# A change to a kernel

A Trainium2 kernel in Tile for eight cores. Each change is traced through the code before it is run; then its result is given, and at the end why.

## The inputs

From the reference program:

~~~python
kernel_name = 'mk_adaln_d1_jaxref_r4_bf691c'
~~~

The reference program's inputs, by name, type and shape, before any split over the cores:

~~~text
L0_attn_x: bfloat16 [8, 1024, 256]
L0_attn_ln_w: bfloat16 [256]
L0_attn_ln_b: bfloat16 [256]
L0_attn_in_proj_w: bfloat16 [256, 1312]
L0_attn_conv_w: bfloat16 [768, 4]
L0_attn_conv_b: bfloat16 [768]
L0_attn_dt_bias: bfloat16 [32]
L0_attn_A_log: bfloat16 [32]
L0_attn_D_skip: bfloat16 [32]
L0_attn_rms_w: bfloat16 [512]
L0_attn_out_proj_w: bfloat16 [512, 256]
L0_attn_mlp_w1: bfloat16 [256, 1024]
L0_attn_mlp_b1: bfloat16 [1024]
L0_attn_mlp_w2: bfloat16 [1024, 256]
L0_attn_mlp_b2: bfloat16 [256]
L0_ffn_w1_w: bfloat16 [1024, 256]
L0_ffn_w1_s: bfloat16 [1024]
L0_ffn_w2_w: bfloat16 [1024, 256]
L0_ffn_w2_s: bfloat16 [1024]
L0_ffn_h1_w: bfloat16 [1024, 1024]
L0_ffn_h1_s: bfloat16 [1024]
L0_ffn_h2_w: bfloat16 [1024, 1024]
L0_ffn_h2_s: bfloat16 [1024]
L0_ffn_w3_w: bfloat16 [256, 1024]
L0_ffn_w3_s: bfloat16 [256]
L0_c: bfloat16 [8, 256]
L0_wmod: bfloat16 [256, 1536]
~~~

## The kernel

This version passes the check below.

~~~python
import numpy as np
import ml_dtypes
from concourse import mybir
BF = mybir.dt.bfloat16
F32 = mybir.dt.float32
ACT = mybir.ActivationFunctionType
OP = mybir.AluOpType
G8 = [list(range(8))]
ALL = ("core_a", "core_b", "hbm")
BLK = (1, 2, 2, 2, 1)
NB = len(BLK)
TI = tuple(sum(BLK[:b]) for b in range(NB))
def input_shard_spec():
    return {
        "L0_attn_x": (ALL, None, None),
        "L0_c": (ALL, None),
        "L0_ffn_w1_w": (ALL, None),
        "L0_ffn_w2_w": (ALL, None),
        "L0_ffn_h1_w": (ALL, None),
        "L0_ffn_h2_w": (ALL, None),
        "L0_ffn_w3_w": (ALL, None),
    }
def _consts():
    k = np.arange(128)
    kk, ii = k[:, None], k[None, :]
    half = (kk // 64) == (ii // 64)
    ident = kk == ii
    tri64 = (kk <= ii) & half
    after = kk > ii
    ones = np.ones((128, 128), bool)
    first = np.broadcast_to(kk < 64, (128, 128))
    after1 = (kk > ii) & (kk < 64)
    ind = np.repeat(kk % 8 == np.arange(8)[None, :], 128, axis=1)
    gm = (kk % 64) <= np.arange(64)[None, :]
    c16 = np.concatenate([np.asarray(a, np.float32) for a in
                          (ident, tri64, after, ones, first, after1, ind, gm)], axis=1)
    s = (k // 8) % 4
    negb = -(s % 2).astype(np.float32)
    mv = (s < 2).astype(np.float32)
    c32 = np.stack([negb, mv, 1 - mv, mv - 1, mv], axis=1).astype(np.float32)
    return c16.astype(ml_dtypes.bfloat16), c32
def kernel(tc, ins, outs):
    nc = tc.nc
    out = outs[0]
    x_d = ins["L0_attn_x"]
    cst = tc.alloc_tile_pool(name="cst", bufs=1)
    wk = tc.alloc_tile_pool(name="wk", bufs=2)
    wk1 = tc.alloc_tile_pool(name="wk1", bufs=1)
    pd = tc.alloc_tile_pool(name="pd", bufs=2, space=_psum())
    pf = tc.alloc_tile_pool(name="pf", bufs=3, space=_psum())
    ps = tc.alloc_tile_pool(name="ps", bufs=3, space=_psum())
    def T(shape, dt, name, tag=None):
        return cst.tile(shape, dt, name=name, tag=tag or name)
    def bc(ap, axis, n):
        a = ap.unsqueeze(axis)
        shp = list(a.shape)
        shp[axis] = n
        return a.to_broadcast(shp)
    xs = T([128, 8, 256], BF, "xs")
    xv = x_d[0].rearrange("(i p) d -> p i d", p=128)
    nc.sync.dma_start(xs[:, 0:1, :], xv[:, 0:1, :])
    crow = T([128, 2], BF, "crow")
    nc.scalar.dma_start(crow[:], ins["L0_c"][:, :].rearrange("o (k p) -> p (o k)", p=128))
    wmod = T([128, 2, 1536], BF, "wmod", "x1")
    wmv = ins["L0_wmod"][:, :].rearrange("(k p) n -> p k n", p=128)
    nc.sync.dma_start(wmod[:, :, 0:512], wmv[:, :, 0:512])
    c16n, c32n = _consts()
    c16_d = nc.inline_tensor(c16n, name="c16_const")
    c32_d = nc.inline_tensor(c32n, name="c32_const")
    c16 = T([128, 1856], BF, "c16")
    c32 = T([128, 5], F32, "c32")
    nc.scalar.dma_start(c16[:, 0:768], c16_d[:, 0:768])
    ident = c16[:, 0:128]
    tri64, after, ones, first, after1 = (c16[:, 128 * j:128 * j + 128] for j in range(1, 6))
    ind = c16[:, 768:1792].rearrange("p (h i) -> p h i", h=8)
    gm = c16[:, 1792:1856]
    R_LW, R_LB, R_CB, R_RMS, R_B1, R_S1, R_S2, R_H1, R_H2, R_S3, R_B2 = 0, 2, 4, 10, 14, 22, 30, 38, 46, 54, 56
    nrow = 58
    rows = T([64, 128], BF, "rows")
    def rowload(eng, key, r0, n):
        eng.dma_start(rows[r0:r0 + n, :], ins[key][:].rearrange("(r c) -> r c", c=128))
    def rowb(key, n, name, eng):
        t = T([128, n], BF, name)
        eng.dma_start(t[:], ins[key][:].unsqueeze(0).to_broadcast([128, n]))
        return t
    w_in = T([128, 2, 1312], BF, "w_in")
    w_iv = ins["L0_attn_in_proj_w"][:, :].rearrange("(k p) n -> p k n", p=128)
    nc.sync.dma_start(w_in[:, :, 512:1312], w_iv[:, :, 512:1312])
    rowload(nc.gpsimd, "L0_attn_ln_w", R_LW, 2)
    rowload(nc.gpsimd, "L0_attn_ln_b", R_LB, 2)
    rowload(nc.gpsimd, "L0_attn_conv_b", R_CB, 6)
    dtb = rowb("L0_attn_dt_bias", 32, "dtb", nc.gpsimd)
    alog = rowb("L0_attn_A_log", 32, "alog", nc.gpsimd)
    cwr = T([6, 128, 4], BF, "cwr")
    nc.sync.dma_start(cwr[:], ins["L0_attn_conv_w"][:, :].rearrange("(r c) k -> r c k", c=128))
    nat = T([128, 2, 1024], BF, "nat", "x2")
    nat1 = wk1.tile([128, 2, 256], BF, name="nat1", tag="g2")
    nat3 = wk1.tile([32, 1024], BF, name="nat3", tag="hg")
    nc.sync.dma_start(nat1[:, 0, :], ins["L0_ffn_w1_w"][:, :])
    nc.sync.dma_start(nat1[:, 1, :], ins["L0_ffn_w2_w"][:, :])
    nc.sync.dma_start(nat[:, 0, :], ins["L0_ffn_h1_w"][:, :])
    nc.sync.dma_start(nat[:, 1, :], ins["L0_ffn_h2_w"][:, :])
    nc.sync.dma_start(nat3[:], ins["L0_ffn_w3_w"][:, :])
    nc.sync.dma_start(xs[:, 1:3, :], xv[:, 1:3, :])
    nc.sync.dma_start(c16[:, 768:1856], c16_d[:, 768:1856])
    nc.sync.dma_start(c32[:], c32_d[:, :])
    nc.sync.dma_start(w_in[:, :, 0:512], w_iv[:, :, 0:512])
    dsk = T([4, 8], BF, "dsk")
    nc.sync.dma_start(dsk[:], ins["L0_attn_D_skip"][:].rearrange("(r c) -> r c", c=8))
    rowload(nc.sync, "L0_attn_rms_w", R_RMS, 4)
    for key, r0 in (("L0_attn_mlp_b1", R_B1), ("L0_ffn_w1_s", R_S1),
                    ("L0_ffn_w2_s", R_S2), ("L0_ffn_h1_s", R_H1), ("L0_ffn_h2_s", R_H2)):
        rowload(nc.sync, key, r0, 8)
    rowload(nc.sync, "L0_ffn_w3_s", R_S3, 2)
    rowload(nc.sync, "L0_attn_mlp_b2", R_B2, 2)
    nc.sync.dma_start(wmod[:, :, 512:1536], wmv[:, :, 512:1536])
    wo = T([128, 4, 256], BF, "wo")
    nc.sync.dma_start(wo[:], ins["L0_attn_out_proj_w"][:, :].rearrange("(k p) n -> p k n", p=128))
    m1 = T([128, 2, 1024], BF, "m1")
    nc.sync.dma_start(m1[:], ins["L0_attn_mlp_w1"][:, :].rearrange("(k p) n -> p k n", p=128))
    m2 = T([128, 8, 256], BF, "m2")
    nc.sync.dma_start(m2[:], ins["L0_attn_mlp_w2"][:, :].rearrange("(k p) n -> p k n", p=128))
    nc.sync.dma_start(xs[:, 3:8, :], xv[:, 3:8, :])
    cols = T([128, 64], F32, "cols")
    kcol = T([128, 32], F32, "kcol")
    modb = T([128, 3, 256], BF, "modb")
    gw = T([128, 256], F32, "gw")
    gab2 = T([128, 256], BF, "gab2")
    mcol = T([128, 8], F32, "mcol")
    hres = T([128, 8, 256], BF, "hres")
    xn1 = T([128, 8, 256], BF, "xn1")
    XT = T([128, 2, 1024], BF, "XT")
    dtv = T([128, 8, 32], F32, "dtv")
    dah = T([128, 8, 4, 4, 8], BF, "dah")
    dal = T([128, 8, 4, 4, 8], BF, "dal")
    S = T([128, 512], BF, "S")
    dD = T([128, 4, 128], BF, "dD")
    dC = T([128, 6, 4, 128], BF, "dC")
    Ar = T([128, 32], F32, "Ar")
    cT = T([128, 2], BF, "cT")
    cB = T([128, 2, 128], BF, "cB")
    xpad = []
    for i in range(2):
        t = T([128, 16, 96], BF, f"xpad{i}")
        nc.vector.memset(t[:], 0.0)
        xpad.append(t)
    nh = T([128, 2], F32, "nh")
    nc.vector.memset(nh[:], -0.5)
    def rstd_of(mv, n, name):
        r = wk.tile([128, 2], F32, name=name + "r")
        v = wk.tile([128, 2], F32, name=name + "v")
        nc.gpsimd.tensor_scalar(v[:, 0:n], mv, 1e-5, None, op0=OP.add)
        nc.gpsimd.tensor_tensor(r[:, 0:n], v[:, 0:n], nh[:, 0:n], op=OP.pow)
        return r
    def ln_stats(src, n, name):
        st = wk.tile([128, 2, 6], F32, name=name + "st")
        mv = wk.tile([128, 2, 2], F32, name=name + "mv")
        for i in range(n):
            nc.vector.bn_stats(st[:, i, :], src[:, i, :])
            nc.vector.bn_aggr(mv[:, i, :], st[:, i, :])
        return mv, rstd_of(mv[:, 0:n, 1], n, name)
    def ln_apply(dst, src, n, stats):
        mv, r = stats
        for i in range(n):
            nc.vector.tensor_scalar(dst[:, i, :], src[:, i, :], mv[:, i, 0:1], r[:, i:i + 1],
                                    op0=OP.subtract, op1=OP.mult)
    def layernorm(dst, src, n, name):
        ln_apply(dst, src, n, ln_stats(src, n, name))
    def to_channels(dst, src, n, scale, bias, act=False):
        for k in range(2):
            tp = ps.tile([128, 2, 128], BF, name="tp", tag="sm")
            for i in range(n):
                nc.tensor.transpose(tp[:, i, :], src[:, i, 128 * k:128 * k + 128], ident)
            tv = tp[:, 0:n, :].rearrange("p a b -> p (a b)")
            if act:
                nc.scalar.activation(dst(k), tv, ACT.Identity, scale=scale(k), bias=bias(k))
            else:
                nc.vector.tensor_scalar(dst(k), tv, scale(k), bias(k), op0=OP.mult, op1=OP.add)
    def tap(m, k):
        return kcol[:, 8 + 6 * k + m:9 + 6 * k + m]
    def lnw(k):
        return cols[:, R_LW + k:R_LW + k + 1]
    def lnb(k):
        return cols[:, R_LB + k:R_LB + k + 1]
    def mod_rows(j):
        mp = pf.tile([128, 2, 256], F32, name="mp", tag="ff")
        for kt in range(2):
            nc.tensor.matmul(mp[:].rearrange("p a b -> p (a b)"), lhsT=cB[:, kt, :],
                             rhs=wmod[:, kt, 512 * j:512 * j + 512], start=kt == 0, stop=kt == 1)
        return mp
    def prep0():
        nc.scalar.activation(cT[:], crow[:], ACT.Silu)
        nc.vector.tensor_copy(cB[:], bc(cT[:], 2, 128))
        return mod_rows(0)
    def prep1():
        rps = ps.tile([128, 64], BF, name="rps", tag="sm")
        nc.tensor.transpose(rps[:, 0:10], rows[0:10, :], ident[0:10, 0:10])
        nc.vector.tensor_copy(cols[:, 0:10], rps[:, 0:10])
        kps = ps.tile([128, 64], BF, name="kps", tag="sm")
        for k in range(4):
            nc.tensor.transpose(kps[:, 8 + 6 * k:14 + 6 * k], cwr[:, :, k], ident[0:6, 0:6])
        nc.vector.tensor_copy(kcol[:, 8:32], kps[:, 8:32])
    def taps(ms, put):
        for m in ms:
            for k in range(4):
                put(dC[:, m, k, :], ident, tap(m, k))
    def on_act(o, i, sc):
        nc.scalar.activation(o, i, ACT.Copy, scale=sc)
    def on_dve(o, i, sc):
        nc.vector.tensor_scalar(o, i, sc, None, op0=OP.mult)
    def on_pool(o, i, sc):
        nc.gpsimd.tensor_scalar(o, i, sc, None, op0=OP.mult)
    def prep2():
        rps = ps.tile([128, 64], BF, name="rps", tag="sm")
        nc.tensor.transpose(rps[:, 0:nrow], rows[0:nrow, :], ident[0:nrow, 0:nrow])
        nc.scalar.copy(cols[:, 10:nrow], rps[:, 10:nrow])
        dsk16 = T([4, 8, 16], BF, "dsk16")
        nc.gpsimd.tensor_copy(dsk16[:], bc(dsk[:], 2, 16))
        kps = ps.tile([128, 64], BF, name="kps", tag="sm")
        nc.tensor.transpose(kps[:, 0:4], dsk16[:].rearrange("p a b -> p (a b)"), ident[0:4, 0:4])
        nc.scalar.copy(kcol[:, 0:4], kps[:, 0:4])
        for t in range(4):
            on_act(dD[:, t, :], ident, kcol[:, t:t + 1])
    def prep3():
        mc = ps.tile([128, 4, 2], F32, name="mc", tag="sm")
        for j in range(8):
            for kt in range(2):
                nc.tensor.matmul(mc[:, j // 2, j % 2:j % 2 + 1], lhsT=wmod[:, kt, 512 + 128 * j:640 + 128 * j],
                                 rhs=cT[:, kt:kt + 1], start=kt == 0, stop=kt == 1)
        ms4 = T([128, 4, 2], F32, "ms4")
        nc.scalar.copy(ms4[:], mc[:])
        ve = nc.gpsimd
        ve.tensor_copy(mcol[:, 0:4:2], ms4[:, 1, :])
        ve.tensor_scalar(mcol[:, 4:8:2], ms4[:, 2, :], 1.0, None, op0=OP.add)
        ga, gb = ms4[:, 0:4:3, :], T([128, 2, 2], F32, "gates")
        mg = T([128, 2, 2], F32, "mg")
        ve.tensor_scalar(mg[:], ga, 0.25, -0.25, op0=OP.max, op1=OP.add)
        sg = T([128, 2, 2], F32, "sg")
        ve.tensor_scalar(sg[:], ga, -0.25, None, op0=OP.min)
        ve.tensor_tensor(mg[:], mg[:], sg[:], op=OP.add)
        ve.tensor_scalar(sg[:], ga, 0.0, 0.5, op0=OP.is_ge, op1=OP.mult)
        ve.tensor_tensor(gb[:], mg[:], sg[:], op=OP.add)
        gv = T([128, 4, 2], F32, "gv")
        gh = T([128, 2], BF, "gh")
        ve.tensor_copy(gv[:, 0, :], gb[:, 0, :])
        ve.tensor_tensor(gv[:, 1, :], gb[:, 0, :], cols[:, R_B2:R_B2 + 2], op=OP.mult)
        ve.tensor_tensor(gv[:, 2, :], gb[:, 1, :], cols[:, R_S3:R_S3 + 2], op=OP.mult)
        ve.tensor_copy(gh[:], gv[:, 2, :])
        ve.tensor_tensor(gv[:, 3, :], gv[:, 2, :], gh[:], op=OP.subtract)
        yield
        dg = wk1.tile([128, 4, 2, 128], BF, name="dg", tag="a")
        for v in range(4):
            for k in range(2):
                on_act(dg[:, v, k, :], ident, gv[:, v, k:k + 1])
        br = pf.tile([128, 2, 256], F32, name="br", tag="ff")
        bw = pf.tile([128, 256], F32, name="bw", tag="ff")
        for v in range(2):
            nc.tensor.matmul(br[:, v, :], lhsT=ones, rhs=dg[:, v, :, :].rearrange("p a b -> p (a b)"), start=True, stop=True)
        for v in range(2, 4):
            nc.tensor.matmul(bw[:], lhsT=ones, rhs=dg[:, v, :, :].rearrange("p a b -> p (a b)"), start=v == 2, stop=v == 3)
        nc.scalar.copy(modb[:, 2, :], br[:, 0, :])
        nc.scalar.copy(gab2[:], br[:, 1, :])
        nc.scalar.copy(gw[:], bw[:])
        yield
    mineA = wk1.tile([128, 2, 2, 128], BF, name="mineA", tag="a")
    mineB = T([128, 2, 8, 128], BF, "mineB", "x3")
    mineC = T([128, 8, 32], BF, "mineC")
    gA = T([128, 8, 512], BF, "gA")
    gB1 = T([128, 8, 1024], BF, "gB1")
    gB2 = T([128, 8, 1024], BF, "gB2")
    gC = T([128, 8, 256], BF, "gC")
    def gather(*pairs):
        with tc.collective(replica_groups=G8, shared_outs=[d[:] for d, _ in pairs], sems=len(pairs)) as cc:
            for (dst, src), recv in zip(pairs, cc.sems):
                cc.remote_dma_broadcast_einops(dst[:], src, remote_sem=recv, repeat="R p f -> S p R f")
            for (dst, src), recv in zip(pairs, cc.sems):
                cc.wait_inc(recv, 16, acquire=[dst[:]])
    def weights():
        ta = pf.tile([128, 4, 128], BF, name="ta", tag="ff")
        for w in range(2):
            for k in range(2):
                nc.tensor.transpose(ta[:, 2 * w + k, :], nat1[:, w, 128 * k:128 * k + 128], ident)
        nc.scalar.copy(mineA[:].rearrange("p a b c -> p (a b) c"), ta[:])
        yield
        for w in range(2):
            tb = pf.tile([128, 8, 128], BF, name="tb", tag="ff")
            for k in range(8):
                nc.tensor.transpose(tb[:, k, :], nat[:, w, 128 * k:128 * k + 128], ident)
            nc.scalar.copy(mineB[:, w, :, :], tb[:])
            yield
        tcp = pf.tile([128, 8, 32], BF, name="tcp", tag="ff")
        for k in range(8):
            nc.tensor.transpose(tcp[:, k, :], nat3[:, 128 * k:128 * k + 128], ident[0:32, 0:32])
        nc.scalar.copy(mineC[:], tcp[:])
        gather((gA, mineA[:].rearrange("p a b c -> p (a b c)")),
               (gB1, mineB[:, 0, :, :].rearrange("p b c -> p (b c)")),
               (gB2, mineB[:, 1, :, :].rearrange("p b c -> p (b c)")),
               (gC, mineC[:].rearrange("p b c -> p (b c)")))
    def A1(mt, kt):
        return gA[:, mt, 128 * kt:128 * kt + 128]
    def A2(mt, kt):
        return gA[:, mt, 256 + 128 * kt:256 + 128 * kt + 128]
    w3r = gC[:].rearrange("p r (k o) -> p k r o", k=8)
    EX = [dict() for _ in range(NB)]
    def norms(b):
        n, i0 = BLK[b], TI[b]
        hn = wk.tile([128, 2, 256], BF, name="hn")
        st = ln_stats(xs[:, i0:i0 + n, :], n, "la")
        yield
        ln_apply(hn, xs[:, i0:i0 + n, :], n, st)
        mp = EX[b].pop("mp", None)
        if mp is not None:
            nc.vector.scalar_tensor_tensor(hn[:, 0, :], mp[:, 1, :], 1.0, hn[:, 0, :], op0=OP.add, op1=OP.mult)
            nc.vector.tensor_tensor(hres[:, 0, :], hn[:, 0, :], mp[:, 0, :], op=OP.add)
        else:
            ve = nc.gpsimd if b in (1, 3) else nc.vector
            ve.tensor_tensor(hn[:, 0:n], hn[:, 0:n], bc(modb[:, 1, :], 1, n), op=OP.mult)
            ve.tensor_tensor(hres[:, i0:i0 + n, :], hn[:, 0:n], bc(modb[:, 0, :], 1, n), op=OP.add)
        hm = wk.tile([128, 2, 256], BF, name="hm")
        st = ln_stats(hres[:, i0:i0 + n, :], n, "lb")
        yield
        ln_apply(hm, hres[:, i0:i0 + n, :], n, st)
        if b == 1:
            yield
        to_channels(lambda k: XT[:, k, 128 * i0:128 * (i0 + n)], hm, n, lnw, lnb, act=b in (2, 3))
        if b == 1:
            yield
        dps = ps.tile([128, 2, 32], F32, name="dps", tag="sm")
        for i in range(n):
            for k in range(2):
                nc.tensor.matmul(dps[:, i, :], lhsT=XT[:, k, 128 * (i0 + i):128 * (i0 + i) + 128],
                                 rhs=w_in[:, k, 1280:1312], start=k == 0, stop=k == 1)
        nc.vector.tensor_tensor(dtv[:, i0:i0 + n, :], dps[:, 0:n], bc(dtb[:], 1, n), op=OP.add)
        yield
    def softplus(i0, i1):
        n = i1 - i0
        nc.scalar.activation(dtv[:, i0:i1, :], dtv[:, i0:i1, :], ACT.Softplus)
        ve = nc.gpsimd
        da = wk1.tile([128, 2, 32], F32, name="da")
        ve.tensor_tensor(da[:, 0:n], dtv[:, i0:i1, :], bc(Ar[:], 1, n), op=OP.mult)
        ve.tensor_scalar(da[:, 0:n], da[:, 0:n], -87.0, None, op0=OP.max)
        for i in range(n):
            dav = bc(da[:, i, :].rearrange("p (r q) -> p r q", q=8), 2, 4)
            ve.tensor_copy(dah[:, i0 + i], dav)
            ve.tensor_tensor(dal[:, i0 + i], dav, dah[:, i0 + i], op=OP.subtract)
    def pre(b):
        n, i0 = BLK[b], TI[b]
        cs = ps.tile([128, 2, 128], F32, name="cs", tag="sm")
        for i in range(n):
            nc.tensor.matmul(cs[:, i, :], lhsT=dah[:, i0 + i].rearrange("p r s q -> p (r s q)"), rhs=tri64,
                             start=True, stop=False)
            nc.tensor.matmul(cs[:, i, :], lhsT=dal[:, i0 + i].rearrange("p r s q -> p (r s q)"), rhs=tri64,
                             start=False, stop=True)
        chi = wk1.tile([128, 2, 128], BF, name="chi")
        nc.vector.tensor_copy(chi[:, 0:n], cs[:, 0:n])
        W = wk1.tile([128, 2, 128], BF, name="W")
        nc.vector.scalar_tensor_tensor(W[:, 0:n], chi[:, 0:n], c32[:, 0:1], cs[:, 0:n], op0=OP.mult, op1=OP.add)
        LT = wk.tile([128, 2, 128], BF, name="LT")
        nc.vector.tensor_scalar(LT[:, 0:n], W[:, 0:n], c32[:, 3:4], c32[:, 4:5], op0=OP.mult, op1=OP.add)
        V = wk1.tile([128, 2, 128], BF, name="V")
        nc.vector.tensor_scalar(V[:, 0:n], W[:, 0:n], c32[:, 1:2], c32[:, 2:3], op0=OP.mult, op1=OP.add)
        Rr = []
        for i in range(n):
            R = wk.tile([128, 8, 128], BF, name="Rr")
            nc.vector.tensor_tensor(R[:], bc(V[:, i, :], 1, 8), ind, op=OP.mult)
            Rr.append(R)
        EX[b].update(LT=LT, Rr=Rr)
    def exps(b):
        n, i0 = BLK[b], TI[b]
        e = EX[b]
        LT = e["LT"]
        cu = ps.tile([128, 2, 5, 32], F32, name="cu", tag="sm")
        for j, lw in enumerate((tri64, after, ones, first, after1)):
            for src, st in ((dah, True), (dal, False)):
                nc.tensor.matmul(cu[:, 0:n, j, :].rearrange("p n (r q) -> p n r q", q=8), lhsT=lw,
                                 rhs=src[:, i0:i0 + n, :, 0, :], start=st, stop=not st)
        ed = wk.tile([128, 2, 5, 32], F32, name="ed")
        nc.scalar.activation(ed[:, 0:n].rearrange("p n a b -> p (n a b)"),
                             cu[:, 0:n].rearrange("p n a b -> p (n a b)"), ACT.Exp)
        e["ed"] = ed
        e["MT"] = [[] for _ in range(n)]
        yield
        for i in range(n):
            for r in range(0, 4, 2):
                MT = wk.tile([128, 16, 64], BF, name="MT", bufs=4)
                df = [pd.tile([128, 512], F32, name=f"df{rr}", tag="diff") for rr in range(2)]
                for rr in range(2):
                    q0 = 32 * (r + rr)
                    for jh in range(2):
                        nc.tensor.matmul(
                            df[rr][64 * jh:64 * jh + 64, :], lhsT=LT[q0:q0 + 32, i, 64 * jh:64 * jh + 64],
                            rhs=e["Rr"][i][q0:q0 + 32, :, 64 * jh:64 * jh + 64],
                            start=True, stop=True, tile_position=(q0, 64 * jh))
                for rr in range(2):
                    nc.scalar.activation(MT[:, 8 * rr:8 * rr + 8, :].rearrange("p h i -> p (h i)"), df[rr][:], ACT.Exp)
                e["MT"][i].append(MT)
                yield
    def clamp(b, only=None):
        for i in range(BLK[b]) if only is None else (only,):
            for MT in EX[b]["MT"][i]:
                nc.vector.tensor_scalar(MT[:], MT[:], 1.0, None, op0=OP.min)
    def inproj(b):
        n, i0 = BLK[b], TI[b]
        tb = 128 * n
        xpre = wk.tile([128, 6, 4 + 256], BF, name="xpre")
        if b == 0:
            nc.vector.memset(xpre[:, :, 0:4], 0.0)
        else:
            pt = 128 * BLK[b - 1]
            nc.gpsimd.tensor_copy(xpre[:, :, 0:4], EX[b - 1]["xpre"][:, :, pt:pt + 4])
        EX[b]["xpre"] = xpre
        for m in (4, 0, 2):
            mmp = pf.tile([128, 2, 256], F32, name="mmp", tag="ff")
            for j in range(2):
                for k in range(2):
                    nc.tensor.matmul(mmp[:, j, 0:tb], lhsT=w_in[:, k, 512 + 128 * (m + j):640 + 128 * (m + j)],
                                     rhs=XT[:, k, 128 * i0:128 * i0 + tb], start=k == 0, stop=k == 1)
            nc.scalar.copy(xpre[:, m:m + 2, 4:4 + tb], mmp[:, :, 0:tb])
            yield
    def conv(b):
        n, i0 = BLK[b], TI[b]
        tb = 128 * n
        e = EX[b]
        xpre = e["xpre"]
        xc = wk.tile([128, 6, 256], BF, name="xc")
        zs = wk.tile([128, 4, 256], BF, name="zs")
        e["xc"], e["zs"] = xc, zs
        for m in (4, 0, 2):
            cp = pf.tile([128, 2, 256], F32, name="mmp", tag="ff")
            for j in range(2):
                for k in range(4):
                    nc.tensor.matmul(cp[:, j, 0:tb], lhsT=dC[:, m + j, k, :], rhs=xpre[:, m + j, 1 + k:1 + k + tb],
                                     start=k == 0, stop=k == 3)
            for j in range(2):
                nc.scalar.activation(xc[:, m + j, 0:tb], cp[:, j, 0:tb], ACT.Silu,
                                     bias=cols[:, R_CB + m + j:R_CB + m + j + 1])
            yield
        for m in range(0, 4, 2):
            mmp = pf.tile([128, 2, 256], F32, name="mmp", tag="ff")
            for j in range(2):
                for k in range(2):
                    nc.tensor.matmul(mmp[:, j, 0:tb], lhsT=w_in[:, k, 128 * (m + j):128 + 128 * (m + j)],
                                     rhs=XT[:, k, 128 * i0:128 * i0 + tb], start=k == 0, stop=k == 1)
            nc.scalar.activation(zs[:, m:m + 2, 0:tb], mmp[:, :, 0:tb], ACT.Silu)
            yield
    def scan_a(b, i):
        e = EX[b]
        xc = e["xc"]
        if True:
            c = TI[b] + i
            t0 = 128 * i
            hs = [slice(t0, t0 + 64), slice(t0 + 64, t0 + 128)]
            xp = ps.tile([128, 5, 128], BF, name="xp", tag="sm")
            for t in range(4):
                nc.tensor.transpose(xp[:, t, :], xc[:, t, t0:t0 + 128], ident)
            nc.tensor.transpose(xp[:, 4, :], xc[:, 4, t0:t0 + 128], ident)
            xq = xpad[c % 2]
            xqw = xq[:].rearrange("p h (a e) -> p h a e", a=2)[:, :, :, 0:16]
            nc.vector.tensor_tensor(xqw, xp[:, 0:4, :].rearrange("p t (h a e) -> p (t h) a e", a=2, e=16),
                                    bc(dtv[:, c, :].rearrange("p (h a) -> p h a", a=2), 3, 16), op=OP.mult)
            Bt = wk.tile([128, 128], BF, name="Bt")
            nc.vector.tensor_copy(Bt[:], xp[:, 4, :])
            gp = ps.tile([128, 128], F32, name="gp", tag="sm")
            for jh in range(2):
                nc.tensor.matmul(gp[64 * jh:64 * jh + 64, 0:64], lhsT=xc[:, 4, hs[jh]], rhs=xc[:, 5, hs[jh]],
                                 start=True, stop=True, tile_position=(0, 64 * jh), skip_group_check=True)
            nc.tensor.matmul(gp[0:64, 64:128], lhsT=xc[:, 4, hs[0]], rhs=xc[:, 5, hs[1]],
                             start=True, stop=True, tile_position=(0, 0), skip_group_check=True)
            GT = wk.tile([128, 64], BF, name="GT")
            nc.vector.tensor_tensor(GT[:], gp[:, 0:64], gm, op=OP.mult)
            GO = wk.tile([64, 64], BF, name="GO")
            nc.vector.tensor_copy(GO[:], gp[0:64, 64:128])
            e["ch", i] = dict(xq=xq, xqw=xqw, Bt=Bt, GT=GT, GO=GO)
    def scan_p(b, i):
        e = EX[b]
        ed = e["ed"]
        h = e["ch", i]
        xqw = h["xqw"]
        if True:
            c = TI[b] + i
            def edh(j, p=128):
                return bc(ed[0:p, i, j, :].rearrange("p (h a) -> p h a", a=2), 3, 16)
            S1 = Sd = xd = None
            if c < 7:
                xd = wk.tile([128, 16, 2, 16], BF, name="xd")
                nc.gpsimd.tensor_tensor(xd[:], xqw, edh(1), op=OP.mult)
            xv = wk.tile([64, 16, 2, 16], BF, name="xv")
            nc.gpsimd.tensor_tensor(xv[:], xqw[0:64], edh(4, 64), op=OP.mult)
            if c > 0:
                S1 = wk.tile([128, 512], BF, name="S1")
                nc.gpsimd.tensor_tensor(S1[:].rearrange("p (h e) -> p h e", e=16),
                                        S[:].rearrange("p (h e) -> p h e", e=16), bc(ed[:, i, 3, :], 2, 16), op=OP.mult)
            if 0 < c < 7:
                Sd = wk.tile([128, 32, 16], F32, name="Sd", bufs=1)
                nc.gpsimd.tensor_tensor(Sd[:], S[:].rearrange("p (h e) -> p h e", e=16),
                                        bc(ed[:, i, 2, :], 2, 16), op=OP.mult)
            h.update(S1=S1, Sd=Sd, xd=xd, xv=xv)
    def scan_m(b, i):
        GT = EX[b]["ch", i]["GT"]
        for MT in EX[b]["MT"][i]:
            nc.vector.tensor_tensor(MT[:], MT[:], bc(GT[:], 1, 16), op=OP.mult)
    def scan_b(b, i):
        e = EX[b]
        xc, ed = e["xc"], e["ed"]
        h = e["ch", i]
        S1, Sd, xd, xv, Bt, GO = h["S1"], h["Sd"], h["xd"], h["xv"], h["Bt"], h["GO"]
        if True:
            c = TI[b] + i
            t0 = 128 * i
            hs = [slice(t0, t0 + 64), slice(t0 + 64, t0 + 128)]
            yop = ps.tile([128, 512], F32, name="yop", tag="sm")
            lo_p = 0 if c > 0 else 64
            if c > 0:
                nc.tensor.matmul(yop[0:64, :], lhsT=xc[:, 5, hs[0]], rhs=S[:], start=True, stop=True,
                                 tile_position=(0, 0))
                nc.tensor.matmul(yop[64:128, :], lhsT=xc[:, 5, hs[1]], rhs=S1[:], start=True, stop=False,
                                 tile_position=(0, 64))
            nc.tensor.matmul(yop[64:128, :], lhsT=GO[:], rhs=xv[:].rearrange("p h a e -> p (h a e)"),
                             start=c == 0, stop=True, tile_position=(0, 64))
            yo = wk.tile([128, 32, 16], BF, name="yo")
            if c == 0:
                nc.gpsimd.memset(yo[0:64], 0.0)
            nc.vector.tensor_tensor(yo[lo_p:128], yop[lo_p:128].rearrange("p (h e) -> p h e", e=16),
                                    bc(ed[lo_p:128, i, 0, :], 2, 16), op=OP.mult)
            if c < 7:
                sp = ps.tile([128, 512], F32, name="sp", tag="sm")
                nc.tensor.matmul(sp[:], lhsT=Bt[:], rhs=xd[:].rearrange("p h a e -> p (h a e)"), start=True, stop=True)
                if c == 0:
                    nc.vector.tensor_copy(S[:], sp[:])
                else:
                    nc.vector.tensor_tensor(S[:], Sd[:].rearrange("p h e -> p (h e)"), sp[:], op=OP.add)
            h["yo"] = yo
    def gated_a(b, i):
        e = EX[b]
        xc, zs = e["xc"], e["zs"]
        if True:
            t0 = 128 * i
            h = e["ch", i]
            xq, MTs, yo = h["xq"], e["MT"][i], h["yo"]
            yps = [ps.tile([128, 4, 64], F32, name=f"yp{jh}", tag="sm") for jh in range(2)]
            for t in range(4):
                for par in range(2):
                    for s in range(4):
                        pr = 4 * t + s
                        hd = 2 * pr + par
                        for jh in range(2):
                            q0 = 64 * jh
                            nc.tensor.matmul(yps[jh][32 * s:32 * s + 32, t, :],
                                             lhsT=xq[q0:q0 + 64, pr, 32 * par:32 * par + 32],
                                             rhs=MTs[hd // 16][q0:q0 + 64, hd % 16, :],
                                             start=(t == 0 and par == 0), stop=False,
                                             skip_group_check=True, tile_position=(q0, 32 * s))
            yg = wk.tile([128, 4, 128], BF, name="yg")
            for jh in range(2):
                sl = slice(t0 + 64 * jh, t0 + 64 * jh + 64)
                for t in range(4):
                    nc.tensor.matmul(yps[jh][:, t, :], lhsT=dD[:, t, :], rhs=xc[:, t, sl], start=False,
                                     stop=False, skip_group_check=True)
                for t in range(4):
                    nc.tensor.matmul(yps[jh][:, t, :], lhsT=yo[:, 8 * t:8 * t + 8, :].rearrange("p h e -> p (h e)"),
                                     rhs=ident[:, 64 * jh:64 * jh + 64], start=False, stop=t == 3,
                                     skip_group_check=True)
                nc.vector.tensor_tensor(yg[:, :, 64 * jh:64 * jh + 64], yps[jh][:], zs[:, :, sl], op=OP.mult)
            y2 = wk.tile([128, 4, 128], BF, name="y2")
            nc.gpsimd.tensor_tensor(y2[:], yg[:], yg[:], op=OP.mult)
            h["yg"], h["y2"] = yg, y2
    def gated_b(b, i):
        e = EX[b]
        h = e["ch", i]
        yg, y2 = h["yg"], h["y2"]
        if i == 0:
            e["o2"] = wk.tile([128, 2, 256], BF, name="o2")
        o2 = e["o2"]
        if True:
            c = TI[b] + i
            op_ = ps.tile([128, 257], F32, name="op_", tag="sm")
            for t in range(4):
                nc.tensor.matmul(op_[:, 0:256], lhsT=yg[:, t, :], rhs=wo[:, t, :], start=t == 0, stop=t == 3)
            for t in range(4):
                nc.tensor.matmul(op_[:, 256:257], lhsT=y2[:, t, :], rhs=ones[:, 0:1], start=t == 0, stop=t == 3)
            ms = wk.tile([128, 1], F32, name="ms")
            nc.vector.tensor_scalar(ms[:], op_[:, 256:257], 1.0 / 512, None, op0=OP.mult)
            rs = rstd_of(ms[:], 1, "rs")
            nc.vector.scalar_tensor_tensor(o2[:, i, :], op_[:, 0:256], rs[:, 0:1], hres[:, c, :],
                                           op0=OP.mult, op1=OP.add)
    def norm2(b):
        n, i0 = BLK[b], TI[b]
        e = EX[b]
        h2 = wk.tile([128, 2, 256], BF, name="h2", tag="hn")
        layernorm(h2, e["o2"], n, "lc")
        e["h2"] = h2
    def tr2(b):
        n = BLK[b]
        i0 = TI[b]
        h2T = wk.tile([128, 2, 256], BF, name="h2T")
        to_channels(lambda k: h2T[:, k, 0:128 * n], EX[b]["h2"], n, lnw, lnb, act=b == 0)
        EX[b]["h2T"] = h2T
    def mlp1(b):
        tb = 128 * BLK[b]
        e = EX[b]
        h2T = e["h2T"]
        a = wk1.tile([128, 8, 256], BF, name="a")
        e["a"] = a
        for m in range(0, 8, 2):
            mmp = pf.tile([128, 2, 256], F32, name="mmp", tag="ff")
            for j in range(2):
                for k in range(2):
                    nc.tensor.matmul(mmp[:, j, 0:tb], lhsT=m1[:, k, 128 * (m + j):128 + 128 * (m + j)],
                                     rhs=h2T[:, k, 0:tb], start=k == 0, stop=k == 1)
            for j in range(2):
                nc.scalar.activation(a[:, m + j, 0:tb], mmp[:, j, 0:tb], ACT.Relu,
                                     bias=cols[:, R_B1 + m + j:R_B1 + m + j + 1])
            yield
    def mlp2(b):
        n, i0 = BLK[b], TI[b]
        e = EX[b]
        o2, a = e["o2"], e["a"]
        xb = wk.tile([128, 2, 256], BF, name="xb")
        nc.gpsimd.tensor_tensor(xb[:, 0:n], xs[:, i0:i0 + n, :], bc(gab2[:], 1, n), op=OP.add)
        for i in range(n):
            c = i0 + i
            mo = pf.tile([128, 256], F32, name="mo", tag="ff")
            for k in range(8):
                nc.tensor.matmul(mo[:], lhsT=a[:, k, 128 * i:128 * i + 128], rhs=m2[:, k, :],
                                 start=k == 0, stop=k == 7)
            at = wk.tile([128, 256], BF, name="at")
            nc.vector.tensor_tensor(at[:], mo[:], o2[:, i, :], op=OP.add)
            nc.vector.tensor_tensor(at[:], at[:], modb[:, 2, :], op=OP.mult)
            nc.vector.tensor_tensor(xn1[:, c, :], at[:], xb[:, i, :], op=OP.add)
            yield
        h3 = wk.tile([128, 2, 256], BF, name="h3", tag="hm")
        st = ln_stats(xn1[:, i0:i0 + n, :], n, "ld")
        yield
        ln_apply(h3, xn1[:, i0:i0 + n, :], n, st)
        e["h3"] = h3
    def tr3(b):
        n = BLK[b]
        h3T = wk.tile([128, 2, 256], BF, name="h3T")
        to_channels(lambda k: h3T[:, k, 0:128 * n], EX[b]["h3"], n, lambda k: mcol[:, 4 + 2 * k:5 + 2 * k],
                    lambda k: mcol[:, 2 * k:2 * k + 1])
        EX[b]["h3T"] = h3T
    def ffn1(b):
        tb = 128 * BLK[b]
        h3T = EX[b]["h3T"]
        hg = wk1.tile([128, 8, 256], BF, name="hg")
        EX[b]["hg"] = hg
        for m in range(8):
            uv = pf.tile([128, 2, 256], F32, name="mmp", tag="ff")
            for k in range(2):
                nc.tensor.matmul(uv[:, 0, 0:tb], lhsT=A1(m, k), rhs=h3T[:, k, 0:tb], start=k == 0, stop=k == 1)
            for k in range(2):
                nc.tensor.matmul(uv[:, 1, 0:tb], lhsT=A2(m, k), rhs=h3T[:, k, 0:tb], start=k == 0, stop=k == 1)
            su = wk.tile([128, 256], BF, name="su")
            nc.scalar.activation(su[:, 0:tb], uv[:, 0, 0:tb], ACT.Silu, scale=cols[:, R_S1 + m:R_S1 + m + 1])
            nc.vector.scalar_tensor_tensor(hg[:, m, 0:tb], uv[:, 1, 0:tb], cols[:, R_S2 + m:R_S2 + m + 1],
                                           su[:, 0:tb], op0=OP.mult, op1=OP.mult)
            if m % 2:
                yield
    hold, held = [], []
    def release():
        hold.pop()
        for g in held:
            g()
        held.clear()
    def ffnh(b, src, w, R_, name):
        tb = 128 * BLK[b]
        src = EX[b][src]
        dst = (T([128, 8, 256], BF, name, "x1") if name == "g1" else
               wk1.tile([128, 8, 256], BF, name=name))
        EX[b][name] = dst
        for m in range(0, 8, 2):
            hp = pf.tile([128, 2, 256], F32, name="mmp", tag="ff")
            for j in range(2):
                for k in range(8):
                    nc.tensor.matmul(hp[:, j, 0:tb], lhsT=w[:, m + j, 128 * k:128 * k + 128], rhs=src[:, k, 0:tb],
                                     start=k == 0, stop=k == 7)
            def gelus(m=m, hp=hp):
                for j in range(2):
                    nc.scalar.activation(dst[:, m + j, 0:tb], hp[:, j, 0:tb], ACT.Gelu,
                                         scale=cols[:, R_ + m + j:R_ + m + j + 1])
            if hold:
                held.append(gelus)
            else:
                gelus()
            yield
    def ffn3(b):
        n, i0 = BLK[b], TI[b]
        g2 = EX[b]["g2"]
        ov = out[:, :, :].rearrange("r (i p) d -> p r i d", p=128)
        ogs = []
        for i in range(n):
            c = i0 + i
            wp = pf.tile([128, 256], F32, name="mo", tag="ff")
            for k in range(8):
                nc.tensor.matmul(wp[:], lhsT=g2[:, k, 128 * i:128 * i + 128], rhs=w3r[:, k], start=k == 0, stop=k == 7)
            ot = wk.tile([128, 256], F32, name="ot")
            nc.vector.tensor_tensor(ot[:], wp[:], gw[:], op=OP.mult)
            of = wk.tile([128, 256], BF, name="of")
            nc.vector.tensor_tensor(of[:], ot[:], xn1[:, c, :], op=OP.add)
            ogs.append((T([128, 8, 256], BF, f"og{c}", "x2" if c % 2 == 0 else "x3"), of[:]))
            if i < n - 1:
                yield
        gather(*ogs)
        for i, (og, _) in enumerate(ogs):
            nc.sync.dma_start(ov[:, :, i0 + i, :], og[:])
        yield
    def run(g):
        for _ in g:
            pass
    def chain(*gs):
        for g in gs:
            yield from g
    def take(g, k):
        for _ in range(k):
            if next(g, g) is g:
                return
    def mixer(b, nn, fh=iter(()), ex=None):
        n = BLK[b]
        scan_a(b, 0)
        scan_p(b, 0)
        yield
        if n > 1:
            scan_a(b, 1)
            yield
        if b > 0:
            scan_m(b, 0)
        scan_b(b, 0)
        if n > 1:
            scan_p(b, 1)
        yield
        gated_a(b, 0)
        take(nn, 1)
        yield
        if n > 1:
            scan_m(b, 1)
            scan_b(b, 1)
        gated_b(b, 0)
        yield
        if n > 1:
            gated_a(b, 1)
            take(nn, 1)
            yield
        if ex is not None:
            hold.append(1)
            take(ex, 2)
            take(fh, 1)
        if n > 1:
            gated_b(b, 1)
        norm2(b)
        if ex is not None:
            take(ex, 1)
            take(fh, 1)
            run(ex)
            release()
            take(fh, 1)
        else:
            yield
            yield
        tr2(b)
        yield
        run(mlp1(b))
        run(nn)
        yield
        run(mlp2(b))
    def interleave(*gs):
        gs = list(gs)
        while gs:
            for g in list(gs):
                if next(g, g) is g:
                    gs.remove(g)
                else:
                    yield
    def prologue():
        n0, n1, n2, w, p3 = norms(0), norms(1), norms(2), weights(), prep3()
        m = mixer(0, iter(()))
        take(n0, 1)
        EX[0]["mp"] = mp = prep0()
        take(n0, 1)
        prep1()
        taps((4, 5), on_dve)
        nc.scalar.activation(Ar[:], alog[:], ACT.Exp)
        taps((0, 1), on_act)
        run(n0)
        nc.vector.tensor_scalar(Ar[:], Ar[:], -1.0, None, op0=OP.mult)
        taps((2, 3), on_pool)
        softplus(0, 1)
        run(inproj(0))
        pre(0)
        nc.vector.tensor_scalar(modb[:, 1, :], mp[:, 1, :], 1.0, None, op0=OP.add)
        nc.vector.tensor_copy(modb[:, 0, :], mp[:, 0, :])
        run(conv(0))
        take(n1, 1)
        e0 = exps(0)
        take(e0, 1)
        take(n1, 1)
        take(m, 1)
        run(e0)
        take(n1, 1)
        clamp(0)
        take(n1, 1)
        prep2()
        scan_m(0, 0)
        take(n1, 1)
        for t in range(4):
            on_pool(wo[:, t, :], wo[:, t, :], cols[:, R_RMS + t:R_RMS + t + 1])
        take(m, 1)
        softplus(1, 1 + BLK[1])
        take(p3, 1)
        take(m, 1)
        pre(1)
        run(w)
        take(p3, 1)
        take(m, 1)
        e1, ip = exps(1), inproj(1)
        take(e1, 1)
        take(ip, 1)
        take(e1, 1)
        take(m, 1)
        take(ip, 1)
        take(e1, 1)
        take(ip, 1)
        take(e1, 1)
        take(n2, 1)
        take(m, 2)
        run(e1)
        take(n2, 1)
        cv = conv(1)
        f1 = ffn1(0)
        fh = chain(ffnh(0, "hg", gB1, R_H1, "g1"), ffnh(0, "g1", gB2, R_H2, "g2"))
        n3, ex, mp = norms(3), exps(2), mlp2(1)
        take(cv, 2)
        take(m, 1)
        take(cv, 1)
        scan_a(1, 0)
        scan_p(1, 0)
        take(m, 2)
        clamp(1, 0)
        run(m)
        scan_m(1, 0)
        take(cv, 1)
        scan_a(1, 1)
        run(cv)
        scan_b(1, 0)
        scan_p(1, 1)
        tr3(0)
        clamp(1, 1)
        scan_m(1, 1)
        take(f1, 1)
        gated_a(1, 0)
        take(f1, 1)
        scan_b(1, 1)
        run(n2)
        take(f1, 1)
        gated_b(1, 0)
        gated_a(1, 1)
        run(f1)
        softplus(TI[2], TI[3])
        take(fh, 1)
        gated_b(1, 1)
        take(fh, 1)
        norm2(1)
        take(n3, 1)
        take(fh, 3)
        tr2(1)
        take(fh, 1)
        run(mlp1(1))
        take(n3, 1)
        run(fh)
        pre(2)
        run(mp)
        ip, f3 = inproj(2), ffn3(0)
        take(ex, 2)
        take(ip, 1)
        take(ex, 1)
        take(ip, 1)
        take(ex, 1)
        tr3(1)
        run(n3)
        take(f3, 1)
        run(ex)
        softplus(TI[3], TI[4])
        run(ip)
        run(f3)
    Eng = mybir.EngineType
    with tc.manual_schedule(engines={Eng.Activation, Eng.PE, Eng.DVE, Eng.Pool}):
        prologue()
        for b in range(1, NB):
            f3 = ffn3(b - 1) if b > 1 else iter(())
            last = b + 1 == NB
            f1 = ffn1(b)
            fh = chain(ffnh(b, "hg", gB1, R_H1, "g1"), ffnh(b, "g1", gB2, R_H2, "g2"))
            if 1 < b and b + 2 < NB:
                softplus(TI[b + 2], TI[b + 2] + BLK[b + 2])
            if not last and b > 1:
                for _ in inproj(b + 1):
                    take(f3, 1)
            run(f3)
            cv = conv(b + 1) if not last else iter(())
            take(cv, 2)
            if b > 1:
                tr3(b)
            if last:
                run(f1)
                run(fh)
                break
            ex = exps(b + 2) if b + 2 < NB else None
            m = mixer(b + 1, norms(b + 3) if b + 3 < NB else iter(()), fh, ex)
            take(f1, 1)
            take(cv, 1)
            if ex is not None:
                pre(b + 2)
            take(f1, 1)
            take(m, 1)
            take(cv, 1)
            take(f1, 1)
            if BLK[b + 1] > 1:
                take(m, 1)
            run(cv)
            clamp(b + 1)
            run(f1)
            for _ in m:
                take(fh, 1)
            run(fh)
        run(ffn3(NB - 1))
    for p in (ps, pf, pd, wk1, wk, cst):
        p.release()
def _psum():
    import concourse.bass as bass
    return bass.MemoryType.PSUM
~~~

## The check

Each version is built for the chip and then run in the instruction-level simulator with its race detector on. The run must end, and the outputs must be finite and agree with the reference within bounds. A version can fail by a data race, a semaphore race, a deadlock, NaN or inf, wrong values, a read of memory that it has not written, or a refusal by the build. The simulator fills memory that was never written with NaN and refuses most reads of bytes that still belong to an earlier tile. Tile gives a tile its slot at its first write; tiles of one tag take their slots in the order in which the code first writes them, while other ready work may be reordered; a deadlock over slots is found when the kernel is built.

## Change 1, to the kernel above

~~~diff
--- before.py
+++ after.py
@@ -248,7 +248,7 @@
         ve.tensor_copy(gh[:], gv[:, 2, :])
         ve.tensor_tensor(gv[:, 3, :], gv[:, 2, :], gh[:], op=OP.subtract)
         yield
-        dg = wk1.tile([128, 4, 2, 128], BF, name="dg", tag="a")
+        dg = T([128, 4, 2, 128], BF, "dg")
         for v in range(4):
             for k in range(2):
                 on_act(dg[:, v, k, :], ident, gv[:, v, k:k + 1])
@@ -262,7 +262,7 @@
         nc.scalar.copy(gab2[:], br[:, 1, :])
         nc.scalar.copy(gw[:], bw[:])
         yield
-    mineA = wk1.tile([128, 2, 2, 128], BF, name="mineA", tag="a")
+    mineA = T([128, 2, 2, 128], BF, "mineA")
     mineB = T([128, 2, 8, 128], BF, "mineB", "x3")
     mineC = T([128, 8, 32], BF, "mineC")
     gA = T([128, 8, 512], BF, "gA")
@@ -611,12 +611,15 @@
                 nc.scalar.activation(a[:, m + j, 0:tb], mmp[:, j, 0:tb], ACT.Relu,
                                      bias=cols[:, R_B1 + m + j:R_B1 + m + j + 1])
             yield
+    def base(b):
+        n, i0 = BLK[b], TI[b]
+        EX[b]["xb"] = xb = wk.tile([128, 2, 256], BF, name="xb")
+        nc.gpsimd.tensor_tensor(xb[:, 0:n], xs[:, i0:i0 + n, :], bc(gab2[:], 1, n), op=OP.add)
     def mlp2(b):
         n, i0 = BLK[b], TI[b]
         e = EX[b]
         o2, a = e["o2"], e["a"]
-        xb = wk.tile([128, 2, 256], BF, name="xb")
-        nc.gpsimd.tensor_tensor(xb[:, 0:n], xs[:, i0:i0 + n, :], bc(gab2[:], 1, n), op=OP.add)
+        xb = e["xb"]
         for i in range(n):
             c = i0 + i
             mo = pf.tile([128, 256], F32, name="mo", tag="ff")
@@ -761,6 +764,8 @@
         run(mlp1(b))
         run(nn)
         yield
+        if b > 0:
+            base(b)
         run(mlp2(b))
     def interleave(*gs):
         gs = list(gs)
@@ -801,15 +806,16 @@
         prep2()
         scan_m(0, 0)
         take(n1, 1)
+        take(m, 1)
+        softplus(1, 1 + BLK[1])
+        take(m, 1)
         for t in range(4):
             on_pool(wo[:, t, :], wo[:, t, :], cols[:, R_RMS + t:R_RMS + t + 1])
-        take(m, 1)
-        softplus(1, 1 + BLK[1])
+        pre(1)
+        take(p3, 1)
         take(p3, 1)
         take(m, 1)
-        pre(1)
-        run(w)
-        take(p3, 1)
+        base(0)
         take(m, 1)
         e1, ip = exps(1), inproj(1)
         take(e1, 1)
@@ -823,6 +829,7 @@
         take(n2, 1)
         take(m, 2)
         run(e1)
+        run(w)
         take(n2, 1)
         cv = conv(1)
         f1 = ffn1(0)
@@ -866,6 +873,7 @@
         run(mlp1(1))
         take(n3, 1)
         run(fh)
+        base(1)
         pre(2)
         run(mp)
         ip, f3 = inproj(2), ffn3(0)
~~~

### Trace

1. Hunks in order.
 - `dg`: from `wk1` tag "a" to its own `cst` tile, [128,4,2,128] bf16, 2048 B per partition.
 - `mineA`: from tag "a" to its own `cst` tile, 1024 B.
 - `base(b)`: new; writes `xb` (`wk`, two slots) on Pool and stores it in `EX[b]`. `mlp2` now reads `e["xb"]`.
 - `mixer`: `if b > 0: base(b)` before `run(mlp2(b))`.
 - Prologue: `take(m, 1)`, `softplus`, another `take(m, 1)`, the `wo` scaling, `pre(1)`, two `take(p3, 1)`, `take(m, 1)`, `base(0)`, `take(m, 1)`. `run(w)` leaves this place.
 - `run(w)` reappears after `run(e1)`.
 - `base(1)` goes before `pre(2)` and `run(mp)`.

2. Space, since `cst` grows by 3072 B. With 32 B rounding, `cst` before the change runs:
 - xs 4096, x1 6144, c16 3712, w_in 5248, x2 4096, x3 4096, wo 2048, m1 4096, m2 4096;
 - hres, xn1 and XT 12288; dah and dal 4096; dtv, S and dD 3072; dC 6144; xpad 6144;
 - gA 8192, gB1 and gB2 32768, gC 4096, modb 1536, gw 1024, cwr 1024;
 - the small tiles, about 3.1 KB.

 That is 121088 B. `wk1`: g2, hg and a at 4096 each, chi, W and V at 512 each, da 256, so 14080 B. `wk`: about 28192 B in two slots, plus MT 4 x 2048 and Sd 2048, so 66624 B. The total is 201792 B before and 204864 B after. The Trainium skill gives about 208 KiB usable per partition, which leaves about 8000 B. It fits.

3. Tag "a". Why did `dg` have to leave it? Before, the writes came as mineA, dg, a. Now `p3` ends before `run(w)`, and `mlp1(0)` also runs before it. With separate tiles, only the `a` of `mlp1` uses the one slot: `a(0)` is written in `mlp1(0)`, last read in `mlp2(0)`, and `a(1)` is written in the later `run(mlp1(1))`. No slot cycle is possible.

4. Count of `take(m, …)`. For n = 1 the yields of `mixer(0)` end these pieces: 1 scan_a and scan_p; 2 scan_b; 3 gated_a; 4 gated_b; 5 norm2; 6 nothing; 7 tr2; 8 mlp1; then mlp2. The passing code takes pieces 2, 3 and 4 in the changed block. The new block has one more:
 - take 2 scan_b(0), softplus(1), take 3 gated_a(0);
 - wo scaling, pre(1), p3 twice, take 4 gated_b(0), base(0), take 5 norm2(0);
 - among `e1`: take 6 nothing; `take(m, 2)` gives tr2(0) and mlp1(0);
 - after `take(cv, 2)`: `take(m, 1)` runs mlp2(0) to its end.

 The later `take(m, 2)` and `run(m)` find an exhausted generator: `next(g, g) is g` returns. Is anything run before its producer? The next steps check that.

5. `wo` scaling. It now comes after gated_a(0). Only `gated_b` reads `wo`, in `rhs=wo[:, t, :]`, and its first call is take 4, after the scaling. The scale `cols[:, R_RMS + t…]` comes from `prep2()`, earlier. Pool operands are all in SBUF. The step closes.

6. `p3`. Its first piece reads `cols[:, R_B2…]` and `R_S3`, written by `prep2`, and `wmod[:, :, 512:1536]` by DMA. The second take writes `modb[:, 2, :]`, `gab2` and `gw`. Both takes precede `base(0)`, which reads `gab2`. The pair `br`, `bw` takes two of three "ff" buffers and both are copied out at once; `mp` had its last reads in the two `modb` copies earlier, so no buffer is held. The order is good.

7. `xb` for every b.
 - b = 0: `base(0)` in the prologue; `mlp2(0)` runs at take 9, and `if b > 0` skips a second call.
 - b = 1: no `mixer(1)` exists; `mp = mlp2(1)` is only created early, and its body, with `xb = e["xb"]`, starts at `run(mp)`, after `base(1)`.
 - b = 2, 3, 4: `mixer(b + 1, …)` in the loop calls `base` right before `mlp2`.

 With two slots, xb0 is last read in mlp2(0), before xb2. Reads cover `xb[:, i, :]` for i < n, exactly the part written. No KeyError and no unwritten read.

8. `softplus(1, 3)` and `pre(1)`. `softplus` needs `dtv[:, 1:3]`, written in the fifth piece of `norms(1)`. The five takes of `n1` all precede it. `pre(1)` reads `dah` and `dal` after that softplus. It writes two `Rr` into two slots; the one of block 0 was last read in `run(e0)`. `LT` has two slots. Closed.

9. Rings under the new order.
 - "hn": hn0, hn1, h2(0), hn2. `h2(0)` is written at take 5 and read by tr2(0) at take 7. hn2 is written at the second `take(n2, 1)`, when hn1 is long dead.
 - "hm": hm0, hm1, h3(0), hm2. mlp2(0) still comes before `run(n2)`, so the sequence holds; hm1 was read by `to_channels` earlier.
 - "MT", four buffers: block 0 uses two, block 1 wants four. Its third waits for the first of block 0, last read by gated_a(0) at take 3, before `e1`.
 - "o2", "h2T", "ed": two live at most.
 - "sm": each tile is written and evacuated within its piece; gated_a holds two, under three.

 Each wait points to an earlier instruction in the fixed order, so no cycle forms.

10. `run(w)` moved. Who reads what it makes, and who reuses what it reads? `gA`, `gB1`, `gB2` and `gC` are first read in `ffn1(0)`, whose body starts at `take(f1, 1)`, well after. `nat1` holds the slot "g2" and `nat3` the slot "hg"; `hg(0)` is first written in that same `ffn1(0)` and `g2` later. `nat` ("x2") and `mineB` ("x3") are reused by `og` tiles in `ffn3(0)` and after. `wmod` ("x1") is reused by `g1`, with both pieces of `p3` done. The weights' gather still precedes the gather of `ffn3(0)` on all eight cores, so the collectives stay in one order. How `tc.collective` guards a peer's arrival is not printed, but the sources, destinations and `cc.wait_inc(recv, 16, …)` keep their form.

11. Could `mineA` be overwritten while the broadcast reads it? In `cst` under its own tag nothing else takes those bytes. The move removes a reuse, adding none.

12. mlp1(0) and mlp2(0) run earlier. mlp1(0) reads `h2T(0)` from tr2(0), `m1`, and `cols[:, R_B1…]` from prep2. mlp2(0) reads `o2(0)` from gated_b(0), `a(0)`, `m2`, `modb[:, 2, :]` and `xb0`; all come before. `hold` is empty there, so no evacuation is deferred. `tr3(0)` reads `h3(0)` later, with `mcol` from p3. The PSUM "ff" tiles of mlp1(0) and mlp2(0) are emptied in the piece that fills them.

13. `base` on Pool reads `xs`, `gab2` and writes `xb`, all SBUF bf16; the rule in the Trainium skill that GpSimd cannot access PSUM is kept. Its values equal those of the old lines in `mlp2`.

14. Weighing. The arithmetic is unchanged, and the reorderings keep every producer ahead of its reader. The riskiest new access is the read of `gab2` in `base(0)`, closed by the two `take(p3, 1)` before it; next is the slot "a", closed by the separate tiles for `dg` and `mineA`. The remaining space of about 8000 B is adequate. The forecast is that the version passes.

Verdict before the run: it passes the check (chance of passing: 90 in 100).

### Result

The version passed the check.

## Why change 1 passed

A near version deadlocked:

~~~text
concourse.bass_interp.DeadlockException: Deadlock detected!
Tile tcp_815 (needed by I-816, InstMatmult from kernel.py::293) is waiting for a slot of tag 'ff' of pool 'pf' (bufs=3); all of that tag's slots are held by ta_789, tb_795, tb_805.
Tile mineA_187 (needed by I-794, InstTensorCopy from kernel.py::283) is waiting for a slot of tag 'a' of pool 'wk1' (bufs=1); all of that tag's slots are held by a_751.
If the tiles on a line above must be live at the same time, raise bufs= for their tag or give some of them another tag.
Core 0, ins I-804, InstTensorCopy from kernel.py::289 deadlocked waiting for instruction I-794, InstTensorCopy from kernel.py::283 to start in instruction I-804
[cut]
~~~

From that version to this one:

~~~diff
--- before.py
+++ after.py
@@ -263,5 +263,5 @@
         nc.scalar.copy(gw[:], bw[:])
         yield
-    mineA = wk1.tile([128, 2, 2, 128], BF, name="mineA", tag="a")
+    mineA = T([128, 2, 2, 128], BF, "mineA")
     mineB = T([128, 2, 8, 128], BF, "mineB", "x3")
     mineC = T([128, 8, 32], BF, "mineC")
~~~

The most fragile point is the moved `run(w)`. The prologue now reaches `run(mlp1(b))` for block 0 in `take(m, 2)`, before `run(w)`; `mlp2(0)`, the last reader of that `a`, comes only at the `take(m, 1)` after `take(cv, 2)`. So `a(0)` is live across the whole of `weights()`. `mineA = T([128, 2, 2, 128], BF, "mineA")` gives the gather source its own `cst` bytes, so it never asks for the one slot of tag "a".

The near version differs in that line alone, with `dg` already separate. Its message says that `mineA_187`, needed by I-794, waits for the slot held by `a_751`. I-804, a later copy in `weights()`, waits for I-794, so `ta_789`, `tb_795` and `tb_805` keep all three "ff" slots and `tcp_815` on the PE cannot start. The matmuls of `mlp2(0)` that would free `a_751` come after those transposes in the manual PE order: the cycle closes. The rule is from the message and the stated slot rule: a tile of a one-buffer tag waits until the earlier tile of its tag gives up the slot.

In the kernel before the change the same tag was safe, because `run(w)` preceded `mlp1(0)`. The other new reads hold too: `gab2` is written by the second `take(p3, 1)`, before `base(0)`.

On a chip. No chip run of this version is shown, and a pass in the simulator leaves that open.

The trace in hindsight. The forecast was right. Step 3 decided it: it sees `mlp1(0)` before `run(w)` and only `a` left on the tag. It asks why `dg` had to leave, though the near version already had `dg` separate and still deadlocked; `mineA` is the deciding tile. It does not follow the cycle through "ff".

Step 10 is false in "`gA`, `gB1`, `gB2` and `gC` are first read in `ffn1(0)`": only `gA` is read there; `gB1` and `gB2` are read in `ffnh`, `gC` in `ffn3`. All come later, so its conclusion stands. That step also rested on the unprinted body of `tc.collective`.

The space total recounts exactly: 204864 B, which leaves about 8000 B free of about 208 KiB. The pass settles the space and slot doubts for the check only.

To carry over. When a producer on a one-buffer tag is moved past another tile of that tag, check whether that tile's last reader now comes later on an engine whose earlier work needs the producer; here a separate tile for `mineA` removes the wait.
